# Cross-attention with residual, then a gated feed-forward layer with quantised weights

A Trainium2 kernel in raw Bass, and a series of changes to it. Each change is traced through the code, then its result is given.

The kernel runs in three stages, `prepare`, `attend` and `feed_forward`, each a block with one instruction stream per engine, ordered by semaphores placed by hand. In `attend`, step 0, a loop over steps 1 to 6 and step 7 handle eight batches of 256 tokens: VectorE normalises the token rows into `xn`, TensorE transposes them and forms scores, ScalarE takes exponentials, and the result is added into `y`. In the matmuls of `attend` and `feed_forward`, operands are split into a high and a low float16 part, and each product is the sum of three partial products. `bias_dots` reduces `xn` against `key_row` into `dots`, one column per token tile, counting on `s_dot`; `softmax` uses them to form `neg`. The feed-forward weights are decoded unit by unit, as a product of a scale, a linear factor and seven quadratic factors of the code, ahead of their use in `feed_forward`; the first units are decoded in `prepare` and `attend`.

## The inputs

The reference program's inputs, by name, type and shape:

~~~text
x: float32 [8, 256, 1024]
ctx_4096: float32 [8, 256, 1024]
L0_xattn_Wq: float32 [1024, 1024]
L0_xattn_bq: float32 [1024]
L0_xattn_Wk: float32 [1024, 1024]
L0_xattn_bk: float32 [1024]
L0_ffn_gate_q: int32 [3584, 1024]
L0_ffn_gate_absmax: float32 [57344]
L0_ffn_up_q: int32 [3584, 1024]
L0_ffn_up_absmax: float32 [57344]
L0_ffn_down_q: int32 [1024, 3584]
L0_ffn_down_absmax: float32 [57344]
~~~

## The kernel

This version passes the check below. Parts that the changes do not touch are left out, as marked.

~~~python
from contextlib import ExitStack
import numpy as np
import concourse.bass as bass
from concourse import mybir
ALU = mybir.AluOpType
ACT = mybir.ActivationFunctionType
AX = mybir.AxisListType
F32 = mybir.dt.float32
F16 = mybir.dt.float16
I32 = mybir.dt.int32
P = 128
BANK = 512
BATCH, SEQ, DIM = 8, 256, 1024
HID = 3584
QBLOCK = 64
TOK = BATCH * SEQ
KT = DIM // P
NT = TOK // P
TB = SEQ // P
CH = HID // P
KB = DIM // QBLOCK
MB = HID // QBLOCK
EPS = 1e-5
SCORE_SCALE = float(DIM) ** -0.5
X_SCALE = 1024.0
W_SCALE = 1024.0
H_BOUND_SCALE = 2.0 ** -5
A_BOUND = 2.0 ** 15
R_BOUND = 2.0 ** 15
K_BOUND = 2.0 ** 14
P_SCALE = 1024.0
TINY = 1e-15
RSQRT_SEED = 0x5F3759DF
NEWTON_STEPS = 3
ZERO_CODE = 7.0
FACTORS = [
    (0.16843146085739136, -2.5078866481781006, 0.005980083718895912),
    (0.16843146085739136, -1.8140839338302612, 0.1702844202518463),
    (0.16843146085739136, -2.2222657203674316, 0.07722912728786469),
    (0.16843144595623016, -0.31645941734313965, 0.07142763584852219),
    (0.16843146085739136, -0.7382349967956543, 0.15366360545158386),
    (0.16843147575855255, -1.310221791267395, 0.17072737216949463),
    (0.16843146085739136, -0.024128910154104233, 0.005195258650928736),
]
NF = len(FACTORS)
OPS = NF + 1
GU_EVENT = {0: (0, 0), 1: (0, 1), 2: (0, 2), 3: (0, 3), 8: (1, 0), 9: (1, 1), 10: (1, 2), 11: (1, 3)}
FIRST_GU_EVENT = {0: (0, 0), 1: (0, 1), 2: (0, 2), 3: (0, 3), 4: (1, 0), 6: (1, 1), 8: (1, 2), 10: (1, 3)}
DOWN_EVENT = {4: 0, 5: 1, 6: 2, 7: 3}
EVENTS = 12
PERIODS = CH // 2
FIRST_UNITS = 4
UNITS = 6 * CH
LEAD = 2
NBLK = TOK // BANK
Q_RING, P_RING = 3, 3
ROW_BANK, COL_BANK = 4, 3
EARLY_UNITS = 3
def unit_of(p, e):
    u = FIRST_UNITS + EVENTS * p + e
    if e < 4:
        return u, 2 * p + 1, (e // 2, e % 2)
    if e < 6:
        return u, 2 * p, (2, e - 4)
    if e < 10:
        return u, 2 * p + 2, ((e - 6) // 2, e % 2)
    return u, 2 * p + 1, (2, e - 10)
def block_of(p, e):
    return (FIRST_GU_EVENT if isinstance(p, int) and p == 0 else GU_EVENT).get(e)
def down_of(p, e):
    return None if isinstance(p, int) and p == 0 else DOWN_EVENT.get(e)
def has_unit(p, e):
    return not (isinstance(p, int) and p == PERIODS - 1 and 6 <= e < 10)
def slot_of(odd, parity):
    return 1 if odd else 2 * parity
def wait(eng, sem, count):
    if not isinstance(count, int) or count > 0:
        eng.wait_ge(sem, count)
PARTS = ((0, 0), (0, 1), (1, 0))
# ... lines 80 to 91 left out
class Units:
    def __init__(self, nc, stack):
        def sb(name, shape, dt):
            return stack.enter_context(nc.sbuf_tensor(name, shape, dt))
        def sem(name):
            return stack.enter_context(nc.semaphore(name))
# ... lines 98 to 108 left out
def load_unit(nc, eng, un, t, u, ring, chunk, kind):
    mat, half = kind
    if mat < 2:
        src = (t.gate_q, t.up_q)[mat][bass.ds(chunk * P, P), half * BANK:(half + 1) * BANK]
        eng.dma_start(un.q[:, ring, :], src).then_inc(un.s_q[ring], 16)
    else:
        src = t.down_q.rearrange("(k p) (c m) -> p k c m", p=P, m=P)[:, 4 * half:4 * half + 4, bass.ds(chunk, 1), :]
        src = src.rearrange("p k o m -> p k (o m)")
        eng.dma_start(un.q[:, ring, :].rearrange("p (k m) -> p k m", k=4), src).then_inc(un.s_q[ring], 16)
def scale_unit(nc, pool, un, t, u, slot, chunk, kind):
    mat, half = kind
    pool.wait_ge(un.s_act, OPS * u + 1)
    if mat < 2:
        tile = un.w[:, slot, :].rearrange("p (b j) -> p b j", j=QBLOCK)
        s = (t.sg, t.su)[mat][:, bass.ds(chunk, 1), half * KB // 2:(half + 1) * KB // 2]
        s = s.rearrange("p o b -> p (o b)").rearrange("p (b j) -> p b j", j=1).broadcast_to([P, KB // 2, QBLOCK])
    else:
        tile = un.w[:, slot, :].rearrange("p (k b j) -> p k b j", k=4, j=QBLOCK)
        s = t.sd[:, 4 * half:4 * half + 4, bass.ds(chunk * 2, 2)]
        s = s.rearrange("p k (b j) -> p k b j", j=1).broadcast_to([P, 4, 2, QBLOCK])
    nc.gpsimd.tensor_tensor(tile, tile, s, ALU.mult).then_inc(un.s_scaled, 1)
def look_up(nc, act, un, u, slot, ring, q_count, even, ops):
    for i in ops:
        if i == 0:
            act.wait_ge(un.s_q[ring], q_count)
            wait(act, un.s_turned, u - P_RING + 1)
            nc.scalar.activation(un.w[:, slot, :], un.q[:, ring, :], ACT.Copy, bias=-ZERO_CODE).then_inc(un.s_act, 1)
        else:
            wait(act, un.s_fac, NF * u + i - 2)
            a, b, _ = FACTORS[i - 1]
            nc.scalar.activation(un.sq[:, (i - even) % 2, :], un.q[:, ring, :], ACT.Square, bias=b,
                                 scale=a).then_inc(un.s_act, 1)
def factors(nc, dve, un, u, slot, even):
    for i in range(NF):
        if i == 0:
            dve.wait_ge(un.s_scaled, u + 1)
        else:
            dve.wait_ge(un.s_fac, NF * u + i)
        dve.wait_ge(un.s_act, OPS * u + i + 2)
        nc.vector.scalar_tensor_tensor(out=un.w[:, slot, :], in0=un.sq[:, (i + 1 - even) % 2, :], scalar=FACTORS[i][2],
                                       in1=un.w[:, slot, :], op0=ALU.add, op1=ALU.mult).then_inc(un.s_fac, 1)
        yield
def turn_unit(nc, pe, un, t, u, slot, bank):
    pe.wait_ge(un.s_fac, NF * (u + 1))
    for k in range(4):
        last = nc.tensor.transpose(t.ps[:, bank, k * P:(k + 1) * P], un.w[:, slot, k * P:(k + 1) * P], t.ident[:, :])
    last.then_inc(un.s_turned, 1)
def keep_hi(nc, act, un, t, u, dst, bank):
    act.wait_ge(un.s_turned, u + 1)
    nc.scalar.copy(dst, t.ps[:, bank, :]).then_inc(un.s_whi, 1)
def keep_lo(nc, dve, un, t, u, hi, lo, bank):
    dve.wait_ge(un.s_whi, u + 1)
    nc.vector.tensor_tensor(lo, t.ps[:, bank, :], hi, ALU.subtract).then_inc(un.s_wlo, 1)
def gate_up_dest(un, odd, mat, half):
    return [un.wgu[:, odd, mat, part, 4 * half:4 * half + 4, :].rearrange("p k m -> p (k m)") for part in range(2)]
def xattn_ffn_kernel(nc, x, ctx, Wq, bq, Wk, bk, gate_q, gate_absmax, up_q, up_absmax, down_q, down_absmax, out):
    with ExitStack() as whole:
        def sb(name, shape, dt):
            return whole.enter_context(nc.sbuf_tensor(name, shape, dt))
# ... lines 168 to 187 left out
        t.ps = whole.enter_context(nc.psum_tensor("ps", [P, 8, BANK], F32))
        un = Units(nc, whole)
        with ExitStack() as attn:
            def sba(name, shape, dt):
                return attn.enter_context(nc.sbuf_tensor(name, shape, dt))
# ... lines 193 to 203 left out
def prepare(nc, t, un):
    with ExitStack() as st:
        def sb(name, shape, dt):
            return st.enter_context(nc.sbuf_tensor(name, shape, dt))
        def sem(name):
            return st.enter_context(nc.semaphore(name))
        ps, y = t.ps, t.y
        HALVES = DIM // BANK
        XQ = 4
# ... lines 213 to 231 left out
        s_acc, s_ahi, s_alo, s_top, s_topall, s_ain, s_self = (
            sem(n) for n in ("s_acc", "s_ahi", "s_alo", "s_top", "s_topall", "s_ain", "s_self"))
        first = [(n, 0, (n // 2, n % 2)) for n in range(EARLY_UNITS)]
        with nc.Block() as block:
            @block.sync
# ... lines 237 to 247 left out
            def _(act):
# ... lines 249 to 253 left out
                act.dma_start(bqk[:, 1, :], t.bk.rearrange("(k p) -> p k", p=P),
                              allow_slow_non_contiguous=True).then_inc(s_b, 16)
                for n, chunk, kind in first:
                    load_unit(nc, act, un, t, n, n % Q_RING, chunk, kind)
                for n, chunk, kind in first:
                    look_up(nc, act, un, n, n % P_RING, n % Q_RING, 16 * (n // Q_RING + 1), n % 2 == 0, range(OPS))
                act.wait_ge(s_ain, 1)
# ... lines 261 to 266 left out
            def _(pool):
# ... lines 268 to 274 left out
                pool.wait_ge(s_scales, 1)
                for n, chunk, kind in first:
                    scale_unit(nc, pool, un, t, n, n % P_RING, chunk, kind)
                pool.wait_ge(s_top, 2)
# ... lines 279 to 299 left out
            def _(dve):
                done = [0]
                def link(op):
                    done[0] += 1
                    op.then_inc(s_self, 1)
                    dve.wait_ge(s_self, done[0])
                def lo_parts(h):
                    for i in range(KT):
                        dve.wait_ge(s_ahi, h * KT + i + 1)
                        cols = slice(h * BANK, (h + 1) * BANK)
                        nc.vector.scalar_tensor_tensor(out=t.A[:, 1, i, cols], in0=ps[:, i, :], scalar=t.a_in[:, 0:1],
                                                       in1=t.A[:, 0, i, cols], op0=ALU.mult, op1=ALU.subtract).then_inc(s_alo, 1)
# ... lines 312 to 324 left out
                nc.vector.tensor_scalar(top[:, 1:2], top[:, 1:2], TINY, None, ALU.max).then_inc(s_top, 1)
                for n, _, _ in first:
                    for _ in factors(nc, dve, un, n, n % P_RING, n % 2 == 0):
                        pass
# ... lines 329 to 355 left out
                for k in range(KT):
                    for j, wt in enumerate((wq, wk)):
                        b = bqk[:, 1 - j, k:k + 1]
                        if k == 0:
                            link(nc.vector.tensor_scalar(sums[:, j, :], wt[:, k, :], b, None, ALU.mult))
                        else:
                            link(nc.vector.scalar_tensor_tensor(out=sums[:, j, :], in0=wt[:, k, :], scalar=b, in1=sums[:, j, :],
                                                                op0=ALU.mult, op1=ALU.add))
# ... lines 364 to 375 left out
def attend(nc, t, un):
    with ExitStack() as st:
        def sb(name, shape, dt):
            return st.enter_context(nc.sbuf_tensor(name, shape, dt))
        def sem(name):
            return st.enter_context(nc.semaphore(name + "_a"))
# ... lines 382 to 389 left out
        R_RING = 4
        R32 = sb("R32", [P, R_RING, SEQ], F32)
        RT = sb("RT", [P, 2, KT, SEQ], F16)
# ... lines 393 to 403 left out
        s_kmax, s_kall, s_kin, s_khi, s_klo, s_ktlo, s_rlo, s_ptlo, s_out = (
            sem(n) for n in ("s_kmax", "s_kall", "s_kin", "s_khi", "s_klo", "s_ktlo", "s_rlo", "s_ptlo", "s_attout"))
        s_xn, s_dot, s_t, s_xhi, s_xlo, s_kev, s_r, s_rev, s_scores, s_neg, s_probs = (
            sem(n) for n in ("s_xn", "s_dot", "s_t", "s_xhi", "s_xlo", "s_kev", "s_r", "s_rev", "s_scores", "s_neg", "s_probs"))
        s_pt, s_ptev, s_att, s_y, s_bn, s_stats, s_ln, s_bias, s_self = (
            sem(n) for n in ("s_pt", "s_ptev", "s_att", "s_y", "s_bn", "s_stats", "s_ln", "s_bias", "s_self"))
        HALVES = DIM // BANK
        XG = TB * HALVES
        ATT = TB * HALVES
        SCALE_AT = range(2, 2 + 2 * TB)
        PROBS_AT = 1
        KEYS_AT = range(4, 4 + XG)
        Y_GROUPS = HALVES * NT // NBLK
        Y_BETWEEN = 2
        X_FINISH = (1, 3)
        X_AT = (4, 2)
        UNIT_BANK = 6
        def unit_dest(u):
            return gate_up_dest(un, 0, u // 2, u % 2)
        def unit_bank(u):
            return UNIT_BANK + u % 2
        later = [unit_of(0, n - FIRST_UNITS) if n >= FIRST_UNITS else (n, 0, (n // 2, n % 2))
                 for n in range(EARLY_UNITS, FIRST_UNITS + LEAD)]
        LATER = {0: later[:2], BATCH - 1: later[2:]}
        FACTORS_AT = {0: (NF, 1, 2, 2), BATCH - 1: (3, 1, 1, 1)}
        def x_group(b, g):
            i, h = g // HALVES, g % HALVES
            cols = slice(h * BANK, (h + 1) * BANK)
            if isinstance(b, int) and b == BATCH:
                return yn[:, i % 2, cols], [t.xT[:, 0, part, 4 * h:4 * h + 4, i * P:(i + 1) * P] for part in range(2)]
            return xn[:, i, cols], [xnT[:, part, 4 * h:4 * h + 4, i * P:(i + 1) * P] for part in range(2)]
        def batches(eng_loop, step):
            step(0, 0)
            with eng_loop(0, (BATCH - 2) // 2) as j:
                step(2 * j + 1, 1)
                step(2 * j + 2, 0)
            step(BATCH - 1, 1)
        with nc.Block() as block:
            @block.sync
            def _(sp):
                def load(b, parity):
                    if not isinstance(b, int) or b > 0:
                        sp.wait_ge(s_ktlo, XG * b)
                    sp.dma_start(keys[:, :, :], ctx_dram[bass.ds(b, 1)].rearrange("o p t d -> p (o t) d")).then_inc(s_keys, 16)
# ... lines 448 to 458 left out
            def _(pool):
                def reduce_max(b):
                    pool.wait_ge(s_kmax, b + 1)
                    nc.gpsimd.tensor_tensor(spare[:, :], kmax[:, :], kmax[:, :], ALU.subtract)
                    nc.gpsimd.partition_all_reduce(kall[:, :], kmax[:, :], P, bass.bass_isa.ReduceOp.max).then_inc(s_kall, 1)
                def step(b, parity):
                    first = isinstance(b, int) and b == 0
                    for o in range(KT):
                        pool.wait_ge(s_rev, KT * b + o + 1)
                        nc.gpsimd.tensor_tensor(RT[:, 1, o, :], R32[:, o % R_RING, :], RT[:, 0, o, :], ALU.subtract).then_inc(s_rlo, 1)
                        if o in SCALE_AT[1::2]:
                            i = (o - SCALE_AT[0]) // 2
                            pool.wait_ge(s_khi, TB * b + i + 1)
                            nc.gpsimd.tensor_tensor(keys16[:, parity, 1, i, :], keys[:, i, :], keys16[:, parity, 0, i, :],
                                                    ALU.subtract).then_inc(s_klo, 1)
                        units = LATER.get(b, ()) if isinstance(b, int) else ()
                        for n in range(o * len(units), (o + 1) * len(units)):
                            if n % OPS == 0:
                                u, chunk, kind = units[n // OPS]
                                scale_unit(nc, pool, un, t, u, u % P_RING, chunk, kind)
                    if not (isinstance(b, int) and b == BATCH - 1):
                        reduce_max(b + 1)
                reduce_max(0)
                batches(nc.gpsimd.Fori, step)
            @block.tensor
            def _(pe):
                def turn(bank, src):
                    for k in range(4):
                        last = nc.tensor.transpose(ps[:, bank, k * P:(k + 1) * P], src[:, k * P:(k + 1) * P], ident[:, :])
                    last.then_inc(s_t, 1)
# ... lines 489 to 495 left out
                def finish(b, parity):
                    pe.wait_ge(s_ptlo, b + 1)
                    pe.wait_ge(s_klo, TB * (b + 1))
                    for i in range(TB):
                        for h in range(HALVES):
# ... lines 501 to 509 left out
                            if isinstance(b, int) and b == BATCH - 1:
                                if XG + Y_BETWEEN + n < Y_GROUPS:
                                    turn_x(BATCH, XG + Y_BETWEEN + n)
                            elif n in X_FINISH:
                                turn_x(b + 2, X_FINISH.index(n))
                def turn_x(b, g):
                    pe.wait_ge(s_xn, TB * b + g // HALVES + 1)
                    if g >= 2:
                        pe.wait_ge(s_xlo, XG * b + g - 1)
                    elif not isinstance(b, int) or b > 0:
                        pe.wait_ge(s_ktlo, XG * b + g - 1)
                    turn(g % 2, x_group(b, g)[0])
                def turn_keys(b, g):
                    if g % HALVES == 0:
                        pe.wait_ge(s_khi, TB * b + g // HALVES + 1)
                    if g < 2:
                        pe.wait_ge(s_xlo, XG * b + XG + g - 1)
                    else:
                        pe.wait_ge(s_ktlo, XG * b + g - 1)
                    turn(g % 2, keys[:, g // HALVES, g % HALVES * BANK:(g % HALVES + 1) * BANK])
                def step(b, parity):
                    first = isinstance(b, int) and b == 0
                    last_one = isinstance(b, int) and b == BATCH - 1
                    if last_one:
# ... lines 534 to 536 left out
                    for o in range(KT):
                        wait(pe, s_rev, KT * b + o - 1)
                        if first and o == 1:
                            pe.wait_ge(s_bias, 1)
                        for k in range(KT):
                            for j, (a, c) in enumerate(PARTS):
                                last = nc.tensor.matmul(ps[:, 2 + o % 2, 0:SEQ], t.A[:, a, k, o * P:(o + 1) * P], xnT[:, c, k, :],
                                                        start=k == 0 and j == 0, stop=k == KT - 1 and j == len(PARTS) - 1)
                        last.then_inc(s_r, 1)
                        if o == PROBS_AT and not first:
                            turn_probs(b - 1)
                        if o == PROBS_AT and first:
                            for u in range(2, EARLY_UNITS):
                                turn_early(u)
                        if o in KEYS_AT:
                            turn_keys(b, o - KEYS_AT[0])
                    if first:
                        for g in range(len(X_FINISH)):
                            turn_x(b + 1, g)
                    else:
                        if last_one:
                            pe.wait_ge(un.s_wlo, FIRST_UNITS)
# ... lines 559 to 573 left out
                def turn_early(u):
                    wait(pe, un.s_wlo, u - 1)
                    turn_unit(nc, pe, un, t, u, u % P_RING, unit_bank(u))
# ... lines 577 to 584 left out
            def _(act):
                def x_hi(b, g):
                    act.wait_ge(s_t, 2 * XG * b + g + 1)
                    if isinstance(b, int) and b == BATCH and g == 0:
                        act.wait_ge(s_klo, TB * BATCH)
                    nc.scalar.copy(x_group(b, g)[1][0], ps[:, g % 2, :].rearrange("p (k t) -> p k t", k=4)).then_inc(s_xhi, 1)
                def step(b, parity):
                    first = isinstance(b, int) and b == 0
                    last_one = isinstance(b, int) and b == BATCH - 1
                    for o in range(KT):
# ... lines 595 to 600 left out
                        if o in SCALE_AT:
                            i, hi = (o - SCALE_AT[0]) // 2, (o - SCALE_AT[0]) % 2 == 0
                            if hi:
                                act.wait_ge(s_kin, b + 1)
                                nc.scalar.activation(keys16[:, parity, 0, i, :], keys[:, i, :], ACT.Copy, scale=k_in[:, 0:1])
                            else:
                                nc.scalar.activation(keys[:, i, :], keys[:, i, :], ACT.Copy, scale=k_in[:, 0:1]).then_inc(s_khi, 1)
                        if o == PROBS_AT and not first:
                            turned_probs(b - 1)
                        if o == PROBS_AT and first:
                            for u in range(2, EARLY_UNITS):
                                keep_hi(nc, act, un, t, u, unit_dest(u)[0], unit_bank(u))
                        if o in KEYS_AT:
# ... lines 614 to 616 left out
                            nc.scalar.copy(keysT[:, 0, 4 * h:4 * h + 4, i * P:(i + 1) * P],
                                           ps[:, g % 2, :].rearrange("p (k t) -> p k t", k=4)).then_inc(s_kev, 1)
                        units = LATER.get(b, ()) if isinstance(b, int) else ()
                        for n in range(o * len(units), (o + 1) * len(units)):
                            u = units[n // OPS][0]
# ... lines 622 to 626 left out
                    for i in range(TB):
                        x_hi(b + 1, len(X_FINISH) + i)
                        act.wait_ge(s_neg, TB * b + i + 1)
                        nc.scalar.activation(probs[:, i, :], ps[:, 4 + i, 0:SEQ], ACT.Exp, bias=neg[:, i:i + 1],
                                             scale=exp_out[:, parity:parity + 1], accum_out=sums[:, i:i + 1]).then_inc(s_probs, 1)
                def turned_probs(b):
                    act.wait_ge(s_pt, b + 1)
                    nc.scalar.activation(probsT[:, 0, :, :].rearrange("p k t -> p (k t)"), ps[:, 4, :], ACT.Copy,
                                         scale=P_SCALE).then_inc(s_ptev, 1)
                for g in range(XG):
                    x_hi(0, g)
                    if g < 2:
                        keep_hi(nc, act, un, t, g, unit_dest(g)[0], unit_bank(g))
                act.wait_ge(s_bias, 1)
                batches(nc.scalar.Fori, step)
                x_hi(BATCH, XG)
                turned_probs(BATCH - 1)
                for g in range(XG + 1, Y_GROUPS):
                    x_hi(BATCH, g)
            @block.vector
            def _(dve):
                LINKS = 6 * TB + 2
                seen = [0]
                def link(b, op):
                    seen[0] += 1
                    op.then_inc(s_self, 1)
                    dve.wait_ge(s_self, LINKS * b + seen[0])
                ln_links = [0]
                def link_ln(op):
                    ln_links[0] += 1
                    op.then_inc(s_ln, 1)
                    dve.wait_ge(s_ln, ln_links[0])
                def normalise(b):
                    for i in range(TB):
                        if not isinstance(b, int) or b >= 1:
                            dve.wait_ge(s_t, 2 * XG * (b - 1) + HALVES * (i + 1))
                            dve.wait_ge(s_dot, TB * b)
                        nt = TB * b + i
                        nc.vector.tensor_scalar(xn[:, i, :], y[:, bass.ds(nt, 1), :].rearrange("p o d -> p (o d)"),
                                                t.mv[:, bass.ds(nt, 1), 0], t.rstd[:, bass.ds(nt, 1)],
                                                ALU.subtract, ALU.mult).then_inc(s_xn, 1)
                def bias_dots(b, parity):
                    for i in range(TB):
                        dve.wait_ge(s_xn, TB * b + i + 1)
                        wait(dve, s_dot, TB * b + i)
                        nc.vector.tensor_tensor_reduce(out=dump[:, :], in0=xn[:, i, :], in1=t.key_row[:, :], scale=1.0, scalar=0.0,
                                                       op0=ALU.mult, op1=ALU.add,
                                                       accum_out=dots[:, parity, i:i + 1]).then_inc(s_dot, 1)
                def x_lo(b, g):
                    hi, lo = x_group(b, g)[1]
                    dve.wait_ge(s_xhi, XG * b + g + 1)
                    nc.vector.tensor_tensor(lo, ps[:, g % 2, :].rearrange("p (k t) -> p k t", k=4), hi,
                                            ALU.subtract).then_inc(s_xlo, 1)
                def normalise_y(i):
                    if i >= 2:
                        dve.wait_ge(s_t, 2 * XG * BATCH + HALVES * (i - 1))
                    nc.vector.tensor_scalar(yn[:, i % 2, :], y[:, i, :], t.mv[:, i, 0:1], t.rstd[:, i:i + 1],
                                            ALU.subtract, ALU.mult).then_inc(s_xn, 1)
                def key_max(b):
                    dve.wait_ge(s_keys, 16 * (b + 1))
                    nc.vector.tensor_reduce(kmax[:, :], keys[:, :, :], axis=AX.XY, op=ALU.max,
                                            apply_absolute_value=True).then_inc(s_kmax, 1)
                def key_scales(b, parity):
                    seen[0] = 0
                    col = slice(parity, parity + 1)
                    dve.wait_ge(s_kall, b + 1)
                    link(b, nc.vector.tensor_scalar(kall[:, :], kall[:, :], TINY, None, ALU.max))
                    link(b, nc.vector.reciprocal(rk[:, :], kall[:, :]))
                    nc.vector.tensor_scalar(k_in[:, :], rk[:, :], K_BOUND, None, ALU.mult).then_inc(s_kin, 1)
                    nc.vector.tensor_scalar(score_out[:, col], kall[:, :], t.r_out[:, :], 1.0 / K_BOUND, ALU.mult, ALU.mult)
                    nc.vector.tensor_scalar(exp_out[:, col], kall[:, :], t.r_out[:, :], SCORE_SCALE / K_BOUND, ALU.mult, ALU.mult)
                    nc.vector.tensor_scalar(att_out[:, col], kall[:, :], 1.0 / (K_BOUND * P_SCALE), None, ALU.mult).then_inc(s_out, 1)
                def keys_lo(b, g):
                    i, h = g // HALVES, g % HALVES
                    dve.wait_ge(s_kev, XG * b + g + 1)
                    if g == XG - 1:
                        dve.wait_ge(s_klo, TB * (b + 1))
                    nc.vector.tensor_tensor(keysT[:, 1, 4 * h:4 * h + 4, i * P:(i + 1) * P],
                                            ps[:, g % 2, :].rearrange("p (k t) -> p k t", k=4),
                                            keysT[:, 0, 4 * h:4 * h + 4, i * P:(i + 1) * P], ALU.subtract).then_inc(s_ktlo, 1)
                def probs_lo(b):
                    dve.wait_ge(s_ptev, b + 1)
                    nc.vector.scalar_tensor_tensor(out=probsT[:, 1, :, :].rearrange("p k t -> p (k t)"), in0=ps[:, 4, :], scalar=P_SCALE,
                                                   in1=probsT[:, 0, :, :].rearrange("p k t -> p (k t)"),
                                                   op0=ALU.mult, op1=ALU.subtract).then_inc(s_ptlo, 1)
                def softmax(b, parity):
                    dve.wait_ge(s_dot, TB * (b + 1))
                    dve.wait_ge(s_out, b + 1)
                    wait(dve, s_y, ATT * b)
                    for i in range(TB):
                        x_lo(b + 1, len(X_FINISH) + i)
                        dve.wait_ge(s_scores, TB * b + i + 1)
                        link(b, nc.vector.reduce_max(mx[:, i:i + 1], ps[:, 4 + i, 0:SEQ], AX.X))
                        link(b, nc.vector.scalar_tensor_tensor(out=row[:, i:i + 1], in0=dots[:, parity, i:i + 1], scalar=1.0 / X_SCALE,
                                                               in1=t.bias_dot[:, :], op0=ALU.mult, op1=ALU.add))
                        link(b, nc.vector.scalar_tensor_tensor(out=top[:, i:i + 1], in0=mx[:, i:i + 1], scalar=score_out[:, parity:parity + 1],
                                                               in1=row[:, i:i + 1], op0=ALU.mult, op1=ALU.add))
                        link(b, nc.vector.tensor_tensor(top[:, i:i + 1], row[:, i:i + 1], top[:, i:i + 1], ALU.subtract))
                        nc.vector.tensor_scalar(neg[:, i:i + 1], top[:, i:i + 1], SCORE_SCALE, None, ALU.mult).then_inc(s_neg, 1)
                    for i in range(TB):
                        dve.wait_ge(s_probs, TB * b + i + 1)
                        link(b, nc.vector.reciprocal(rsum[:, parity, i:i + 1], sums[:, i:i + 1]))
                        link(b, nc.vector.tensor_scalar(rsum[:, parity, i:i + 1], rsum[:, parity, i:i + 1],
                                                        att_out[:, parity:parity + 1], None, ALU.mult))
                def residual(b, parity):
                    for i in range(TB):
                        for h in range(HALVES):
                            n = i * HALVES + h
                            tile = y[:, bass.ds(TB * b + i, 1), h * BANK:(h + 1) * BANK].rearrange("p o d -> p (o d)")
                            dve.wait_ge(s_att, ATT * b + n + 1)
                            nc.vector.scalar_tensor_tensor(out=tile, in0=ps[:, 6 + n % 2, :], scalar=rsum[:, parity, i:i + 1],
                                                           in1=tile, op0=ALU.mult, op1=ALU.add).then_inc(s_y, 1)
                            if n in X_FINISH:
                                x_lo(b + 2, X_FINISH.index(n))
                def scales_of_most():
                    dve.wait_ge(s_stats, BATCH - 2)
                    most = slice(0, TB * (BATCH - 2))
                    for i in range(TB * (BATCH - 2)):
                        last = nc.vector.bn_aggr(t.mv[:, i, :], t.all_stats[:, i, :, :].rearrange("p a b -> p (a b)"))
                    link_ln(last)
                    for _ in rsqrt(nc, t.rstd[:, most], t.mv[:, most, 1], t.guess[:, most], t.var[:, most], link_ln):
                        pass
                def statistics(b):
                    for i in range(TB):
                        for h in range(HALVES):
                            tile = y[:, bass.ds(TB * b + i, 1), h * BANK:(h + 1) * BANK].rearrange("p o d -> p (o d)")
                            last = nc.vector.bn_stats(stats[:, i, h, :], tile)
                    last.then_inc(s_bn, 1)
                    dve.wait_ge(s_bn, b + 1)
                    nc.vector.tensor_copy(t.all_stats[:, bass.ds(TB * b, TB), :, :], stats[:, :, :, :]).then_inc(s_stats, 1)
                def step(b, parity):
                    first = isinstance(b, int) and b == 0
                    last_one = isinstance(b, int) and b == BATCH - 1
                    key_scales(b, parity)
                    if first:
                        for u in range(2, EARLY_UNITS):
                            keep_lo(nc, dve, un, t, u, *unit_dest(u), unit_bank(u))
                    else:
                        probs_lo(b - 1)
                    if last_one:
                        keep_lo(nc, dve, un, t, EARLY_UNITS, *unit_dest(EARLY_UNITS), unit_bank(EARLY_UNITS))
                        scales_of_most()
                        normalise_y(0)
                        normalise_y(1)
                    elif not first:
                        normalise(b + 1)
                        bias_dots(b + 1, 1 - parity)
                    units = LATER.get(b, ()) if isinstance(b, int) else ()
                    todo = (0 for u, _, _ in units for _ in factors(nc, dve, un, u, u % P_RING, u % 2 == 0))
                    for g in range(XG):
                        if units:
                            for _, _ in zip(range(FACTORS_AT[b][g]), todo):
                                pass
                        keys_lo(b, g)
                        if first and g == 0:
                            dve.wait_ge(s_bias, 1)
                            bias_dots(0, 0)
                        if first and g == 1:
                            normalise(1)
                    for _ in todo:
                        pass
                    if first:
                        for g in range(len(X_FINISH)):
                            x_lo(b + 1, g)
                    else:
                        residual(b - 1, 1 - parity)
                    if last_one:
                        normalise_y(2)
                    softmax(b, parity)
                    if first:
                        bias_dots(1, 1)
                    if not last_one:
                        key_max(b + 1)
                    if not first and not last_one:
                        statistics(b - 1)
                normalise(0)
                for g in range(XG):
                    x_lo(0, g)
                key_max(0)
                nc.vector.tensor_scalar(t.query_col[:, :], ps[:, COL_BANK, 0:KT], t.r_in[:, :], None, ALU.mult)
                nc.vector.tensor_copy(t.bias_dot[:, :], ps[:, COL_BANK, KT:KT + 1])
                nc.vector.tensor_copy(t.key_row[:, :].rearrange("p (h n) -> p h n", h=HALVES),
                                      ps[:, ROW_BANK:ROW_BANK + HALVES, :]).then_inc(s_bias, 1)
                for u in range(2):
                    keep_lo(nc, dve, un, t, u, *unit_dest(u), unit_bank(u))
                batches(nc.vector.Fori, step)
                x_lo(BATCH, XG)
                probs_lo(BATCH - 1)
                normalise_y(3)
                x_lo(BATCH, XG + 1)
                halves = iter([(i, half) for i in range(NT - 2 * TB, NT - TB) for half in range(HALVES)])
                def some_statistics(count):
                    for _, (i, half) in zip(range(count), halves):
                        nc.vector.bn_stats(t.all_stats[:, i, half, :], y[:, i, half * BANK:(half + 1) * BANK])
                some_statistics(2)
                for n in range(ATT):
                    i, h = n // HALVES, n % HALVES
                    cols = slice(h * BANK, (h + 1) * BANK)
                    dve.wait_ge(s_att, ATT * (BATCH - 1) + n + 1)
                    nc.vector.scalar_tensor_tensor(out=y[:, NT - TB + i, cols], in0=ps[:, 6 + n % 2, :], scalar=rsum[:, 1, i:i + 1],
                                                   in1=y[:, NT - TB + i, cols], op0=ALU.mult, op1=ALU.add).then_inc(s_y, 1)
                    if XG + Y_BETWEEN + n < Y_GROUPS:
                        x_lo(BATCH, XG + Y_BETWEEN + n)
                    if 0 < n < ATT - 1:
                        some_statistics(1)
def feed_forward(nc, t, un):
    with ExitStack() as st:
        def sb(name, shape, dt):
            return st.enter_context(nc.sbuf_tensor(name, shape, dt))
        def sem(name):
            return st.enter_context(nc.semaphore(name + "_f"))
# ... lines 838 to 847 left out
        HALVES = DIM // BANK
        OUT = NT * HALVES
        STORES = (4, 4, 4, 2, 1, 1)
        LATE_STEPS = 2
        XG = HALVES * NT // NBLK
        def weights_of(chunk_odd, down_parity, kind):
            mat, half = kind
            if mat < 2:
                return gate_up_dest(un, chunk_odd, mat, half)
            return [wd[:, slot_of(chunk_odd, down_parity), part, half * BANK:(half + 1) * BANK] for part in range(2)]
# ... lines 858 to 865 left out
        def ahead(p, e, lead=LEAD):
            return (p, e + lead) if e + lead < EVENTS else (p + 1, e + lead - EVENTS)
        def exists(p, e):
            if isinstance(p, int) and p >= PERIODS:
                return False
            return has_unit(p, e)
        def count(p, e):
            u = FIRST_UNITS + EVENTS * p + e
            return u - 4 if isinstance(p, int) and p == PERIODS - 1 and e >= 10 else u
        def periods(eng_loop, period):
            period(0, 0)
            with eng_loop(0, (PERIODS - 2) // 2) as j:
                period(2 * j + 1, 1)
                period(2 * j + 2, 0)
            period(PERIODS - 1, (PERIODS - 1) % 2)
        def slot_number(u, e):
            return u if isinstance(u, int) else FIRST_UNITS + e
        def x_part(n, part):
            i, half = n // HALVES, n % HALVES
            i, n = i % (BANK // P), i // (BANK // P)
            return t.xT[:, n, part, 4 * half:4 * half + 4, i * P:(i + 1) * P]
        def next_x(p, e):
            return range((e + 1) * XG, (e + 2) * XG) if isinstance(p, int) and p == 0 and e < NBLK - 1 else ()
        with nc.Block() as block:
            @block.sync
            def _(sp):
                def load(u, ring, pair, chunk, kind):
                    if kind != (2, 0):
                        sp.wait_ge(un.s_act, OPS * (u + pair - Q_RING + 1))
                    load_unit(nc, sp, un, t, u, ring, chunk, kind)
                def period(p, parity):
                    for e in range(EVENTS):
                        if exists(p, e) and (e >= LEAD or not (isinstance(p, int) and p == 0)):
                            _, chunk, kind = unit_of(p, e)
                            u = count(p, e)
                            if not exists(p, e - 1) and kind == (2, 0):
                                sp.wait_ge(un.s_act, OPS * (u - Q_RING + 1))
                            load(u, slot_number(u, e) % Q_RING, e in (3, 9), chunk, kind)
# ... lines 904 to 912 left out
                def scale(p, e):
                    if exists(p, e):
                        _, chunk, kind = unit_of(p, e)
                        u = count(p, e)
                        scale_unit(nc, pool, un, t, u, slot_number(u, e) % P_RING, chunk, kind)
# ... lines 918 to 924 left out
                def period(p, parity):
                    for e in range(EVENTS):
                        scale(*ahead(p, e, LEAD + 1))
                        if block_of(p, e):
                            hidden_lo(p, parity, e)
# ... lines 930 to 932 left out
            def _(act):
                def x_hi(n):
                    act.wait_ge(s_xt, n - XG + 1)
                    nc.scalar.copy(x_part(n, 0), ps[:, 6 + n % 2, :].rearrange("p (k t) -> p k t", k=4)).then_inc(s_xhi, 1)
                def unit_args(p, e):
                    u = count(p, e)
                    k = slot_number(u, e)
                    q_count = 16 * (k // Q_RING + 1)
                    if not isinstance(u, int):
                        q_count = q_count + 16 * (EVENTS // Q_RING) * p
                    return u, k % P_RING, k % Q_RING, q_count, e % 2 == 0
                def weights_hi(p, parity, e):
                    keep_hi(nc, act, un, t, count(p, e), dest(parity, e)[0], e % 2)
# ... lines 946 to 954 left out
                def hidden_hi(p, parity, e):
                    odd, n = block_of(p, e)
                    act.wait_ge(s_h, NBLK * (2 * p + odd) + n + 1)
                    nc.scalar.copy(h[:, slot_of(odd, parity), 0, n * BANK:(n + 1) * BANK], act_buf[:, n % 2, :]).then_inc(s_hhi, 1)
                def period(p, parity):
                    for e in range(EVENTS):
                        p2, e2 = ahead(p, e)
                        args = unit_args(p2, e2) if exists(p2, e2) else None
                        groups = next_x(p, e)
                        if exists(p, e):
# ... lines 965 to 979 left out
            def _(dve):
                def norm(i):
                    wait(dve, s_xt, HALVES * (i - 1) - XG)
                    nc.vector.tensor_scalar(xn[:, i % 2, :], y[:, i, :], t.mv[:, i, 0:1], t.rstd[:, i:i + 1],
                                            ALU.subtract, ALU.mult).then_inc(s_xn, 1)
                def x_lo(n):
                    dve.wait_ge(s_xhi, n - XG + 1)
                    nc.vector.tensor_tensor(x_part(n, 1), ps[:, 6 + n % 2, :].rearrange("p (k t) -> p k t", k=4),
                                            x_part(n, 0), ALU.subtract).then_inc(s_xlo, 1)
                def weights_lo(p, parity, e):
                    keep_lo(nc, dve, un, t, count(p, e), *dest(parity, e), e % 2)
# ... lines 991 to 1004 left out
                def period(p, parity):
                    wait(dve, s_silu, 2 * NBLK * p)
                    nc.vector.tensor_copy(gate_now[:, :], t.gate_out[:, bass.ds(2 * p, 2)]).then_inc(s_gate, 1)
                    for e in range(EVENTS):
# ... lines 1009 to 1015 left out
                        for n in next_x(p, e):
# ... lines 1017 to 1023 left out
                            for _, _ in zip(range(LATE_STEPS), late):
                                pass
                        if down_of(p, e) is not None:
                            for n in range(OUT // 4):
                                add_down(p - 1, down_of(p, e) * OUT // 4 + n)
# ... lines 1029 to 1034 left out
                def link(op):
                    seen[0] += 1
                    op.then_inc(s_self, 1)
                    dve.wait_ge(s_self, seen[0])
# ... lines 1039 to 1055 left out
            def _(pe):
                def turn(u, slot, bank):
                    pe.wait_ge(un.s_wlo, u - 1)
                    turn_unit(nc, pe, un, t, u, slot, bank)
# ... lines 1060 to 1091 left out
                def down_ready(p):
                    pe.wait_ge(s_hlo, NBLK * (2 * p + 2))
                    pe.wait_ge(un.s_wlo, count(p, EVENTS - 1) + 1)
                def period(p, parity):
                    for e in range(EVENTS):
# ... lines 1097 to 1099 left out
                        if e == 0:
                            pe.wait_ge(un.s_wlo, FIRST_UNITS + EVENTS * (p - 1) + 10 if not isinstance(p, int) or p else FIRST_UNITS)
                        if block_of(p, e) == (1, 0):
                            pe.wait_ge(un.s_wlo, FIRST_UNITS + EVENTS * p + 4)
# ... lines 1104 to 1117 left out
_INS = ["x", "ctx_4096", "L0_xattn_Wq", "L0_xattn_bq", "L0_xattn_Wk", "L0_xattn_bk", "L0_ffn_gate_q",
        "L0_ffn_gate_absmax", "L0_ffn_up_q", "L0_ffn_up_absmax", "L0_ffn_down_q", "L0_ffn_down_absmax"]
def kernel(**inputs):
# ... lines 1121 to 1124 left out
    for name in _INS:
        a = np.ascontiguousarray(inputs[name])
        arrays[f"in_{name}"] = a
        args.append(nc.dram_tensor(f"in_{name}", a.shape, mybir.dt.from_np(a.dtype), kind="ExternalInput").ap())
    args.append(nc.dram_tensor("out_0", (BATCH, SEQ, DIM), F32, kind="ExternalOutput").ap())
# ... lines 1130 to 1133 left out
~~~

## The check

Each version is built for the chip and then run in the instruction-level simulator with its race detector on. The run must end, and the outputs must be finite and agree with the reference within bounds. A version can fail by a data race (a PSUM bank conflict among them), a semaphore race, a deadlock, NaN or inf, wrong values, a read of memory that it has not written, or a refusal by the build. The simulator fills memory that was never written with NaN and refuses most reads of bytes that still belong to an earlier tile.

## Change 1, to the kernel above

~~~diff
--- before.py
+++ after.py
@@ -761,6 +761,8 @@
                     if first:
                         for u in range(2, EARLY_UNITS):
                             keep_lo(nc, dve, un, t, u, *unit_dest(u), unit_bank(u))
+                        dve.wait_ge(s_bias, 1)
+                        bias_dots(0, 0)
                     else:
                         probs_lo(b - 1)
                     if last_one:
~~~

The change adds a wait on `s_bias` and a call of `bias_dots(0, 0)` after the early `keep_lo` calls of the first `step`, keeping the existing call in the `keys_lo` loop. Two things are to be checked: whether both passes' writes of `dump` and `dots` are ordered, and whether each count of `s_dot` that `normalise` and `softmax` await still stands for the dots they need.

`bias_dots(0, 0)` issues two reductions into `dump`. Its line `wait(dve, s_dot, TB * b + i)` emits nothing for i = 0 and asks for 1 for i = 1. The added pass takes `s_dot` from 0 to 2, so its own pair is ordered. Before the kept pass come seven factors of unit 3; the seventh waits for the `s_fac` increment of the sixth, and on VectorE's strict FIFO queue that stands behind the added pass.

In the kept pass, i = 0 writes `dump` and brings `s_dot` to 3. Then i = 1 asks again for 1, a count the added pass reached, and for `s_xn` at 2, which `normalise(0)` supplied. Neither orders its write of `dump` behind the write of i = 0. The Trainium skill's VectorE page says the drain between operations is no data-visibility fence, so this is a data race.

The counts fail too. `normalise(1)` awaits 2, which the added pass alone supplies, so the kept pass's reads of `xn` are uncovered; `softmax(1)` awaits 4, which batch 0 alone supplies. Both are issued after the `dump` write.

Verdict: it fails with a data race.

Result: the version failed with a data race.

~~~text
RaceCondition: Single-core race (core 0)
WRITE(dump) without proper synchronization with prior op WRITE(dump) which is DVE instruction #197, but this WRITE is only synchronized with DVE instructions through #194.
Prior Instruction I-2884 : DVE TENSOR_TENSOR_REDUCE wait:S[s_xn_a]>=1 out=[dt.float32@dump_set:[[1024, 128], [1, 1024]], dt.float32@dots_set:[[4, 128], [1, 1]]] in=[dt.float32@xT_set+2048:[[16384, 128], [1, 1024]], dt.float32@key_row_set:[[1024, 128], [1, 1024]], 0, 1] isa_opcode=174 verify=True op_name=TENSOR_TENSOR_REDUCE rd1_en=True subdim=0 shape=CustomDveShape.TTSS imm2=0.0 row=1 perf_max=0 stateful=False 
[cut]
~~~

## Change 2, to the kernel above

~~~diff
--- before.py
+++ after.py
@@ -660,7 +660,6 @@
                     for i in range(TB):
                         if not isinstance(b, int) or b >= 1:
                             dve.wait_ge(s_t, 2 * XG * (b - 1) + HALVES * (i + 1))
-                            dve.wait_ge(s_dot, TB * b)
                         nt = TB * b + i
                         nc.vector.tensor_scalar(xn[:, i, :], y[:, bass.ds(nt, 1), :].rearrange("p o d -> p (o d)"),
                                                 t.mv[:, bass.ds(nt, 1), 0], t.rstd[:, bass.ds(nt, 1)],
@@ -768,9 +767,10 @@
                         scales_of_most()
                         normalise_y(0)
                         normalise_y(1)
-                    elif not first:
+                    else:
                         normalise(b + 1)
-                        bias_dots(b + 1, 1 - parity)
+                        if not first:
+                            bias_dots(b + 1, 1 - parity)
                     units = LATER.get(b, ()) if isinstance(b, int) else ()
                     todo = (0 for u, _, _ in units for _ in factors(nc, dve, un, u, u % P_RING, u % 2 == 0))
                     for g in range(XG):
@@ -778,11 +778,6 @@
                             for _, _ in zip(range(FACTORS_AT[b][g]), todo):
                                 pass
                         keys_lo(b, g)
-                        if first and g == 0:
-                            dve.wait_ge(s_bias, 1)
-                            bias_dots(0, 0)
-                        if first and g == 1:
-                            normalise(1)
                     for _ in todo:
                         pass
                     if first:
@@ -790,11 +785,13 @@
                             x_lo(b + 1, g)
                     else:
                         residual(b - 1, 1 - parity)
+                    if first:
+                        dve.wait_ge(s_bias, 1)
+                        bias_dots(0, 0)
+                        bias_dots(1, 1)
                     if last_one:
                         normalise_y(2)
                     softmax(b, parity)
-                    if first:
-                        bias_dots(1, 1)
                     if not last_one:
                         key_max(b + 1)
                     if not first and not last_one:
~~~

The change drops the `s_dot` wait from `normalise`, moves `normalise(1)` ahead of the `keys_lo` loop, and issues `bias_dots(0, 0)` and `bias_dots(1, 1)` together before the first `softmax`. Two things are to be checked: whether every write of `xn` by `normalise` is ordered after earlier reads of it, and whether `bias_dots(0, 0)` finds batch 0 in `xn`.

`normalise(1)` is now issued before any `bias_dots`, so the earlier readers of `xn` are batch 0's four groups of transposes, counted 1 to 4 on `s_t`. Its remaining wait asks for 2 before tile 0 and 4 before tile 1. For b from 2 to 7, `normalise(b)` runs in step b - 1 behind `key_scales`, whose two `link` calls await `s_self`. `bias_dots(b - 1)` was issued in the step before, and the Trainium skill's PSUM page makes VectorE's queue strict FIFO. The same `s_t` wait covers the transposes of batch b - 1. Every write of `xn` is ordered.

`xn[:, i, :]` has no batch index, and `bias_dots(0, 0)` now follows both writes of `normalise(1)`; the factors between them wait on `s_fac`, so the read is ordered. It finds batch 1, not batch 0.

`softmax` puts these dots into `row`, forms `top` as `mx` times `score_out` plus `row`, then takes `row` minus `top`. The dots cancel. Any rounding left sits in `neg`, one value per query, which scales the exponentials and `sums` alike, and `reciprocal` of `sums` removes it. The outputs stay correct.

Verdict: it passes the check.

Result: the version passed the check.

## Change 3, on top of change 2

~~~diff
--- before.py
+++ after.py
@@ -660,6 +660,7 @@
                     for i in range(TB):
                         if not isinstance(b, int) or b >= 1:
                             dve.wait_ge(s_t, 2 * XG * (b - 1) + HALVES * (i + 1))
+                            dve.wait_ge(s_dot, TB * b)
                         nt = TB * b + i
                         nc.vector.tensor_scalar(xn[:, i, :], y[:, bass.ds(nt, 1), :].rearrange("p o d -> p (o d)"),
                                                 t.mv[:, bass.ds(nt, 1), 0], t.rstd[:, bass.ds(nt, 1)],
@@ -760,6 +761,8 @@
                     if first:
                         for u in range(2, EARLY_UNITS):
                             keep_lo(nc, dve, un, t, u, *unit_dest(u), unit_bank(u))
+                        dve.wait_ge(s_bias, 1)
+                        bias_dots(0, 0)
                     else:
                         probs_lo(b - 1)
                     if last_one:
@@ -785,13 +788,11 @@
                             x_lo(b + 1, g)
                     else:
                         residual(b - 1, 1 - parity)
-                    if first:
-                        dve.wait_ge(s_bias, 1)
-                        bias_dots(0, 0)
-                        bias_dots(1, 1)
                     if last_one:
                         normalise_y(2)
                     softmax(b, parity)
+                    if first:
+                        bias_dots(1, 1)
                     if not last_one:
                         key_max(b + 1)
                     if not first and not last_one:
~~~

The change restores the `s_dot` wait in `normalise`, moves `bias_dots(0, 0)` ahead of `normalise(1)` in the first `step`, and moves `bias_dots(1, 1)` after the first `softmax`. Two things are to be checked: whether every `s_dot` count awaited by `normalise` and `softmax` comes from `bias_dots` calls already issued, and whether each `bias_dots` reads its own batch from `xn`.

In step 0 the order is now `bias_dots(0, 0)`, `normalise(1)`, the `keys_lo` loop, `softmax(0)`, `bias_dots(1, 1)`. The first call raises `s_dot` to 2; `normalise(1)` awaits `TB * b`, which is 2, and `softmax(0)` awaits 2. The last call raises it to 4, and `normalise(2)` in step 1 awaits 4. In steps b = 1 to 6, `normalise(b + 1)` awaits 2(b + 1), supplied by batches 0 to b, and `softmax(b)` awaits the same count. `softmax(7)` awaits 16, reached when batch 7's dots, issued in step 6, are done. Each count comes from calls already issued, so none of these `s_dot` waits blocks the queue for good.

`bias_dots(0, 0)` awaits `s_xn` at 1 and 2, the increments of `normalise(0)`, and `key_row` is covered by `dve.wait_ge(s_bias, 1)`. `normalise(1)` cannot overwrite `xn` until `s_dot` is 2, when both reads have completed. `bias_dots(1, 1)` awaits `s_xn` at 3 and 4, from `normalise(1)`, and `normalise(2)` waits for its completion. Later batches repeat this pairing, so each call reads its own batch.

Verdict: it passes the check.

Result: the version passed the check.
